# A change to a kernel

A Trainium2 kernel in Tile for eight cores. Each change is traced through the code before it is run; then its result is given, and at the end why.

## The inputs

From the reference program:

~~~python
kernel_name = 'mk_decoder_preln_d1_seqx_r8_d90bc3'
~~~

The reference program's inputs, by name, type and shape, before any split over the cores:

~~~text
x: bfloat16 [64, 64, 128]
ctx_1024: bfloat16 [64, 64, 128]
L0_attn_W_DQ: bfloat16 [128, 32]
L0_attn_b_DQ: bfloat16 [32]
L0_attn_W_UQ: bfloat16 [32, 1024]
L0_attn_b_UQ: bfloat16 [1024]
L0_attn_W_DKV: bfloat16 [128, 32]
L0_attn_b_DKV: bfloat16 [32]
L0_attn_W_UK: bfloat16 [32, 1024]
L0_attn_b_UK: bfloat16 [1024]
L0_attn_W_UV: bfloat16 [32, 1024]
L0_attn_b_UV: bfloat16 [1024]
L0_attn_W_QR: bfloat16 [32, 256]
L0_attn_b_QR: bfloat16 [256]
L0_attn_W_KR: bfloat16 [128, 32]
L0_attn_b_KR: bfloat16 [32]
L0_attn_W_O: bfloat16 [1024, 128]
L0_attn_b_O: bfloat16 [128]
L0_xattn_Wg: bfloat16 [128, 8]
L0_xattn_bg: bfloat16 [8]
L0_xattn_W1: bfloat16 [8, 128, 512]
L0_xattn_b1: bfloat16 [8, 512]
L0_xattn_W2: bfloat16 [8, 512, 128]
L0_xattn_b2: bfloat16 [8, 128]
L0_ffn_gate_w: bfloat16 [32, 128]
L0_ffn_gate_bias: bfloat16 [32]
L0_ffn_w_gate: bfloat16 [32, 64, 128]
L0_ffn_w_up: bfloat16 [32, 64, 128]
L0_ffn_w_down: bfloat16 [32, 128, 64]
L0_ffn_sh_gate: bfloat16 [128, 128]
L0_ffn_sh_up: bfloat16 [128, 128]
L0_ffn_sh_down: bfloat16 [128, 128]
~~~

## The kernel

This version passes the check below.

~~~python
import math
from concourse import bass, mybir
from concourse.libnrt import PhysicalAddress, logical_to_physical_core_id, get_dma_mask_from_physical
BF = mybir.dt.bfloat16
HF = mybir.dt.float16
F32 = mybir.dt.float32
ALU = mybir.AluOpType
ACTF = mybir.ActivationFunctionType
AX = mybir.AxisListType
ET = mybir.EngineType
ROWS = (("core_a", "core_b", "hbm"), None, None)
NG = 2
TG = 512 // NG
JT = TG // 128
NB = TG // 64
NBP = NB // 2
PB = 64 // JT
def input_shard_spec():
    return {"x": ROWS, "ctx_1024": ROWS}
def bc(ap, dim, n):
    shape = list(ap.shape)
    shape[dim] = n
    return ap.broadcast_to(shape)
class Sched:
    HOP = 0.17
    LOOK = 0.3
    warm_until = 0.0
    warm = None
    def __init__(self, banks):
        self.free = {"pe": 0.0, "act": 0.0, "dve": 0.0, "pool": 0.0}
        self.queued = dict.fromkeys(self.free, 0.0)
        self.events = {}
        self.banks = [0.0] * banks
        self.chains = []
        self.order = 0
    def spawn(self, prio, gen, urgent=False):
        c = {"p": (prio, self.order), "g": gen, "t": 0.0, "r": None, "k": None, "u": urgent}
        self.order += 1
        self.chains.append(c)
        self.step(c, None)
    def step(self, c, value):
        while True:
            try:
                r = c["g"].send(value)
            except StopIteration:
                self.chains.remove(c)
                return
            value = None
            if r[0] == "set":
                self.events[r[1]] = c["t"]
                continue
            if r[0] == "free":
                self.banks.append(c["t"])
                continue
            c["r"], c["k"] = r, None
            return
    def ready(self, c):
        r = c["r"]
        if r[0] == "until":
            if any(e not in self.events for e in r[1:]):
                return None
            return max([c["t"]] + [self.events[e] for e in r[1:]])
        if r[0] == "bank":
            if len(self.banks) < r[1]:
                return None
            return max(c["t"], sorted(self.banks)[r[1] - 1])
        return c["t"]
    def run(self):
        while self.chains:
            moved = True
            while moved:
                moved = False
                for c in sorted(self.chains, key=lambda c: c["p"]):
                    if c["r"][0] == "until":
                        t = self.ready(c)
                        if t is not None:
                            c["t"] = t
                            self.step(c, None)
                            moved = True
            cand = []
            for c in sorted(self.chains, key=lambda c: c["p"]):
                r = c["r"]
                if r[0] == "until":
                    continue
                if r[0] == "bank":
                    t = self.ready(c)
                    if t is None:
                        continue
                    cand.append((max(t, self.free["pe"]), c))
                else:
                    if c["k"] is None:
                        opts = r[0] if isinstance(r[0], dict) else {r[0]: r[1]}
                        bias = r[1] if isinstance(r[0], dict) and r[1] else {}
                        c["k"], c["c"] = min(opts.items(), key=lambda o: max(
                            c["t"], self.free[o[0]] + self.queued[o[0]]) + o[1] + bias.get(o[0], 0.0))
                        self.queued[c["k"]] += c["c"]
                    cand.append((max(c["t"], self.free[c["k"]]), c))
            assert cand, [(c["p"], c["r"]) for c in self.chains]
            best = None
            for start, c in cand:
                if best is not None and start >= best[0] - 1e-9:
                    continue
                if c["k"] is not None and any(
                        y["u"] and y["k"] == c["k"] and y["p"] < c["p"] and start < sy < start + min(self.LOOK, c["c"] - 0.05)
                        for sy, y in cand):
                    continue
                best = (start, c)
            start, c = best
            if c["r"][0] == "bank":
                k = sorted(self.banks)[:c["r"][1]]
                for x in k:
                    self.banks.remove(x)
                c["t"] = max([c["t"]] + k)
                self.step(c, None)
                continue
            if c["k"] == "pe" and self.free["pe"] < self.warm_until:
                while start - self.free["pe"] > 0.25:
                    self.warm()
                    self.free["pe"] += 0.22
                start = max(start, self.free["pe"])
            e, cost = c["k"], c["c"]
            self.queued[e] -= cost
            self.free[e] = start + cost
            c["t"] = start + cost + self.HOP
            self.step(c, e)
def kernel(tc, ins, outs):
    nc = tc.nc
    A = lambda n: ins["L0_attn_" + n]
    X = lambda n: ins["L0_xattn_" + n]
    F = lambda n: ins["L0_ffn_" + n]
    out = outs[0]
    xv = ins["x"][:].flatten_outer_dims().rearrange("(g p j) d -> g p j d", g=NG, p=128)
    cv = ins["ctx_1024"][:].flatten_outer_dims().rearrange("(g p j) d -> g p j d", g=NG, p=128)
    of = out[:].flatten_outer_dims().rearrange("(r g p j) d -> r g p j d", r=8, g=NG, p=128)
    sync, act, dve, pool, pe = nc.sync, nc.scalar, nc.vector, nc.gpsimd, nc.tensor
    with (
        tc.sbuf_pool(name="const", bufs=1) as cst,
        tc.sbuf_pool(name="work", bufs=2) as wk,
        tc.psum_pool(name="psum", bufs=6) as psp,
        tc.psum_pool(name="accp", bufs=2) as accp,
    ):
        act.preload_act_table_set("natural_log_exp_and_others")
        zeros = cst.tile([128, 512], BF, name="zeros")
        dve.memset(zeros[:], 0.0)
        idb = cst.tile([128, 128], BF, name="idb")
        idh = cst.tile([128, 128], HF, name="idh")
        for t in (idh, idb):
            dve.memset(t[:], 0.0)
            pool.affine_select(out=t[:], in_=t[:], compare_op=ALU.not_equal, fill=1.0, base=0,
                               pattern=[[-1, 128]], channel_multiplier=1)
        ones = cst.tile([1, 256], BF, name="ones")
        dve.memset(ones[:], 1.0)
        kz = [cst.tile([128, 2, TG], HF, name=f"kz{g}") for g in range(NG)]
        cq = [cst.tile([33, TG], HF, name=f"cq{g}") for g in range(NG)]
        ckz = [cst.tile([128, NBP, 2, 32], HF, name=f"ckz{g}") for g in range(NG)]
        for g in range(NG):
            dve.memset(kz[g][64:128, 0, :], 0.0)
            dve.memset(kz[g][0:64, 1, :], 0.0)
            dve.memset(ckz[g][64:128, :, 0, :], 0.0)
            dve.memset(ckz[g][0:64, :, 1, :], 0.0)
            dve.memset(cq[g][32:33, :], 1.0)
        bones = cst.tile([128, 2, 32], BF, name="bones")
        dve.memset(bones[:], 0.0)
        dve.memset(bones[0:64, 0, :], 1.0)
        dve.memset(bones[64:128, 1, :], 1.0)
        x_all = cst.tile([128, NG, JT, 128], BF, name="x_all")
        x_sb = [x_all[:, g] for g in range(NG)]
        sync.dma_start(out=x_all[:], in_=xv.rearrange("g p j d -> p g j d"))
        stack = cst.tile([98, 1024], BF, name="stack")
        sync.dma_start(out=stack[0:32, :], in_=A("W_UQ")[:, :])
        sync.dma_start(out=stack[32:33, :], in_=A("b_UQ")[:].unsqueeze(0))
        sync.dma_start(out=stack[33:65, :], in_=A("W_UK")[:, :])
        sync.dma_start(out=stack[65:97, :], in_=A("W_UV")[:, :])
        sync.dma_start(out=stack[97:98, :], in_=A("b_UV")[:].unsqueeze(0))
        wcat = cst.tile([128, 4, 32], BF, name="wcat")
        wdq = cst.tile([128, 32], BF, name="wdq")
        sync.dma_start(out=wcat[:, 0, :], in_=A("W_DKV")[:, :])
        sync.dma_start(out=wcat[:, 1, :], in_=A("W_KR")[:, :])
        sync.dma_start(out=wdq[:], in_=A("W_DQ")[:, :])
        rowb = cst.tile([1, 160], BF, name="rowb")
        pool.dma_start(out=rowb[:, 0:32], in_=A("b_DKV")[:].unsqueeze(0))
        pool.dma_start(out=rowb[:, 32:64], in_=A("b_KR")[:].unsqueeze(0))
        pool.dma_start(out=rowb[:, 128:160], in_=A("b_DQ")[:].unsqueeze(0))
        wg = cst.tile([128, 8], BF, name="wg")
        pool.dma_start(out=wg[:], in_=X("Wg")[:, :])
        bg = cst.tile([128, 8], BF, name="bg")
        gb = cst.tile([128, 32], BF, name="gb")
        pool.dma_start(out=bg[:], in_=bc(X("bg")[:].unsqueeze(0), 0, 128))
        pool.tensor_copy(wcat[:, 2:4, :], wcat[:, 0:2, :])
        pool.tensor_copy(rowb[:, 64:128], rowb[:, 0:64])
        qr = cst.tile([33, 8, 32], BF, name="qr")
        sync.dma_start(out=qr[0:32], in_=A("W_QR")[:, :].rearrange("c (h r) -> c h r", h=8))
        sync.dma_start(out=qr[32:33], in_=A("b_QR")[:].rearrange("(o h r) -> o h r", o=1, h=8))
        c_sb = cst.tile([128, NG, JT, 128], BF, name="c")
        sync.dma_start(out=c_sb[:], in_=cv.rearrange("g p j d -> p g j d"))
        pool.dma_start(out=gb[:], in_=bc(F("gate_bias")[:].unsqueeze(0), 0, 128))
        wo = cst.tile([128, 8, 128], BF, name="wo")
        sync.dma_start(out=wo[:], in_=A("W_O")[:, :].rearrange("(h d) o -> d h o", h=8))
        bo = cst.tile([128, 128], BF, name="bo")
        sync.dma_start(out=bo[:], in_=bc(A("b_O")[:].unsqueeze(0), 0, 128))
        w1 = cst.tile([127, 8, 512], BF, name="w1")
        w1r = cst.tile([127, 8, 512], BF, name="w1r")
        for q in range(2):
            es_ = slice(4 * q, 4 * q + 4)
            sync.dma_start(out=w1[:, es_, :], in_=X("W1")[es_, 0:127].rearrange("e d f -> d e f"))
        w1p = cst.tile([128, 8, 512], HF, name="w1p")
        pool.dma_start(out=w1p[127:128], in_=X("b1")[:, :].unsqueeze(0))
        b2 = cst.tile([8, 128], BF, name="b2")
        gwn = cst.tile([32, 128], BF, name="gwn")
        w2 = cst.tile([128, 8, 4, 128], BF, name="w2")
        w2v = X("W2")[:].rearrange("e (p q) d -> p e q d", q=4)
        wgn = cst.tile([128, 17, 128], BF, name="wgn")
        wun = cst.tile([128, 17, 128], BF, name="wun")
        wdn = cst.tile([128, 17, 128], BF, name="wdn")
        cdr = nc.dram_tensor("cdr", [8, 512], HF)
        for q in range(2):
            es_ = slice(4 * q, 4 * q + 4)
            sync.dma_start(out=w1r[:, es_, :], in_=bc(X("W1")[es_, 127:128].rearrange("e d f -> d e f"), 0, 127))
        sync.dma_start(out=b2[:], in_=X("b2")[:, :])
        sync.dma_start(out=gwn[:], in_=F("gate_w")[:, :])
        def ffn_load(t, n, s):
            sync.dma_start(out=t[:, 0:16, :], in_=F(n)[:].rearrange("e i h -> (e i) h").rearrange("(p k) h -> p k h", k=16))
            sync.dma_start(out=t[:, 16, :], in_=F(s)[:, :])
        ffn_load(wgn, "w_gate", "sh_gate")
        def late_loads_b():
            sync.dma_start(out=cdr[:, :], in_=cT1[:])
            for g in range(NG):
                sync.dma_start(out=w2[:, 4 * g:4 * g + 4], in_=w2v[:, 4 * g:4 * g + 4])
                sync.dma_start(out=cB[:, :, TG * g:TG * g + TG], in_=bc(cdr[:, TG * g:TG * g + TG].unsqueeze(0), 0, 128))
            ffn_load(wun, "w_up", "sh_up")
            sync.dma_start(
                out=wdn[:, 0:16, :].rearrange("p k h -> p (k h)").rearrange("p (e i) -> p e i", e=32),
                in_=F("w_down")[:].rearrange("e h i -> h e i"))
            sync.dma_start(out=wdn[:, 16, :], in_=F("sh_down")[:, :])
        gm = cst.tile([33, 8, 64], HF, name="gm")
        pool.tensor_copy(gm[:, :, 32:64], qr[:])
        gbx = cst.tile([128, 32], F32, name="gbx")
        pool.tensor_scalar(gbx[:], gb[:], 2.0, 1.0, ALU.mult, ALU.add)
        nhalf = cst.tile([128, JT], F32, name="nhalf")
        dve.memset(nhalf[:], -0.5)
        def bank(dt=F32, n=512):
            return psp.tile([128, n], dt, name="ps")
        S = Sched(6)
        th = cst.tile([128, 8, 98], BF, name="th")
        uvo = cst.tile([128, 2, 128], HF, name="uvo")
        y0 = cst.tile([128, 128], F32, name="y0")
        xpy = [cst.tile([128, JT, 128], F32, name=f"xpy{g}") for g in range(NG)]
        xT1, xT3 = ([cst.tile([128, TG], HF, name=f"xT{i}_{g}") for g in range(NG)] for i in (1, 3))
        ENG = {"act": act, "dve": dve, "pool": pool}
        def copy(e, out, in_):
            (act.copy if e == "act" else dve.tensor_copy)(out, in_)
        def fold_T():
            yield ("until", "stack")
            yield ("bank", 1)
            pt = bank(BF, 1024)
            ptv = pt[:, 0:784].rearrange("p (h c) -> p h c", h=8)
            yield ("pe", 0.35)
            for h in range(8):
                pe.transpose(ptv[:, h, :], stack[:, 128 * h:128 * h + 128], idb[0:98, 0:98])
            e = yield ({"act": 0.7, "dve": 0.47}, 0)
            copy(e, th[:], ptv)
            yield ("free",)
            yield ("set", "th")
        def fold_gm():
            yield ("until", "th", "qr")
            yield ("bank", 1)
            pa = bank()
            yield ("pe", 0.22)
            for h in range(8):
                pe.matmul(pa[0:33, 32 * h:32 * h + 32], lhsT=th[:, h, 0:33], rhs=th[:, h, 33:65], start=True, stop=True)
            e = yield ({"act": 0.27, "dve": 0.33}, 0)
            copy(e, gm[:, :, 0:32], pa[0:33, 0:256].rearrange("p (h c) -> p h c", h=8))
            yield ("free",)
            yield ("set", "gm")
        def fold_uvo():
            yield ("until", "th", "wo")
            yield ("bank", 1)
            pu = bank()
            yield ("pe", 0.53)
            for hh in range(2):
                for hp in range(4):
                    h = 2 * hp + hh
                    pe.matmul(pu[32 * hp:32 * hp + 32, 128 * hh:128 * hh + 128], lhsT=th[:, h, 65:97], rhs=wo[:, h, :],
                              start=True, stop=True, tile_position=(0, 32 * hp))
            yield ("act", 0.27)
            act.copy(uvo[:], pu[:, 0:256].rearrange("p (a o) -> p a o", a=2))
            yield ("free",)
            yield ("set", "uvo")
        def fold_y0():
            yield ("until", "th", "wo")
            yield ("bank", 1)
            py = bank()
            yield ("pe", 0.53)
            for h in range(8):
                pe.matmul(py[:, 0:128], lhsT=bc(th[:, h, 97:98], 1, 128), rhs=wo[:, h, :], start=(h == 0), stop=(h == 7))
            yield ("dve", 0.2)
            dve.tensor_tensor(y0[:], py[:, 0:128], bo[:], ALU.add)
            yield ("free",)
            for g in range(NG):
                yield ("pool", 0.63)
                pool.tensor_tensor(xpy[g][:], x_sb[g], bc(y0[:].unsqueeze(1), 1, JT), ALU.add)
                yield ("set", ("xpy", g))
        xh2 = [cst.tile([128, JT, 128], HF, name=f"xh2_{g}") for g in range(NG)]
        for g in range(NG):
            pool.memset(xh2[g][:, :, 127:128], 1.0)
        xs = [cst.tile([128, 8, TG], HF, name=f"xs{g}") for g in range(NG)]
        cB = cst.tile([128, 8, 512], HF, name="cB")
        cT1 = cst.tile([8, 512], HF, name="cT1")
        def layernorm_T(g, n, src, dst, batch_major=False, on_pool=False):
            yield ("until", ("ln", n, g))
            st = wk.tile([128, JT, 6], F32, name="st")
            mv = wk.tile([128, JT, 2], F32, name="mv")
            rs = wk.tile([128, JT], F32, name="rs")
            xh = xh2[g] if n == 2 else wk.tile([128, JT, 128], HF, name="xh")
            w = 127 if n == 2 else 128
            yield ("dve", 0.41)
            for j in range(JT):
                dve.bn_stats(st[:, j, :], src[:, j, :])
            yield ("dve", 0.2)
            for j in range(JT):
                dve.bn_aggr(mv[:, j, :], st[:, j, :])
            if on_pool:
                yield ("pool", 0.95)
                pool.tensor_scalar(rs[:], mv[:, :, 1], 1e-5, None, ALU.add)
                pool.tensor_tensor(rs[:], rs[:], nhalf[:], ALU.pow)
            else:
                yield ("act", 0.1)
                act.activation(rs[:], mv[:, :, 1], ACTF.Ln, bias=1e-5)
                yield ("act", 0.1)
                act.activation(rs[:], rs[:], ACTF.Exp, scale=-0.5)
            yield ("set", ("rstd", n, g))
            yield ("dve", 0.51)
            for j in range(JT):
                dve.tensor_scalar(xh[:, j, 0:w], src[:, j, 0:w], mv[:, j, 0:1], rs[:, j:j + 1], ALU.subtract, ALU.mult)
            yield ("bank", 1)
            pt = bank(HF, 1024)
            yield ("pe", 0.14)
            for j in range(JT):
                pe.transpose(pt[:, 128 * j:128 * j + 128], xh[:, j, :], idh[:])
            if n == 2:
                yield ("until", ("cB", g))
                for e0, m in ((0, 1), (1, 1), (2, 2), (4, 2), (6, 2)):
                    yield ("dve", 0.065 + 0.135 * m)
                    dve.tensor_tensor(xs[g][:, e0:e0 + m, :], bc(pt[:, 0:TG].unsqueeze(1), 1, m),
                                      cB[:, e0:e0 + m, TG * g:TG * g + TG], ALU.mult)
                    for e in range(e0, e0 + m):
                        yield ("set", ("xs", g, e))
                yield ("free",)
                return
            xT = dst[g]
            e = yield ({"act": 0.27, "dve": 0.2}, 0)
            if batch_major:
                copy(e, xT[:].rearrange("q (b j p) -> q j b p", b=NB, j=JT),
                     pt[:, 0:TG].rearrange("q (j b p) -> q j b p", j=JT, b=NB))
            else:
                copy(e, xT[:], pt[:, 0:TG])
            yield ("free",)
            yield ("set", ("xT", n, g))
        NJ = NG * JT
        def ctx_gate():
            yield ("until", "c", "wg")
            cj = c_sb[:].rearrange("p g j d -> p (g j) d")
            yield ("bank", 1)
            pt = bank(BF, 1024)
            yield ("pe", 0.27)
            for j in range(NJ):
                pe.transpose(pt[:, 128 * j:128 * j + 128], cj[:, j, :], idb[:])
            cT = wk.tile([128, 512], BF, name="cT", bufs=1)
            e = yield ({"act": 0.48, "dve": 0.33}, 0)
            copy(e, cT[:], pt[:, 0:512])
            yield ("free",)
            yield ("bank", 1)
            pl = bank()
            yield ("pe", 0.27)
            for j in range(NJ):
                pe.matmul(pl[:, 8 * j:8 * j + 8], lhsT=cT[:, 128 * j:128 * j + 128], rhs=wg[:], start=True, stop=True)
            lg = wk.tile([128, NJ, 8], F32, name="lg", bufs=1)
            m8 = wk.tile([128, NJ, 8], F32, name="m8", bufs=1)
            d = wk.tile([128, NJ, 8], F32, name="gd", bufs=1)
            sel = wk.tile([128, NJ, 8], F32, name="gsel", bufs=1)
            sm = wk.tile([128, NJ], F32, name="gsm", bufs=1)
            yield ("dve", 0.1)
            dve.tensor_tensor(lg[:], pl[:, 0:8 * NJ].rearrange("p (j e) -> p j e", j=NJ),
                              bc(bg[:].unsqueeze(1), 1, NJ), ALU.add)
            yield ("free",)
            yield ("dve", 0.31)
            for j in range(NJ):
                dve.max(m8[:, j, :], lg[:, j, :])
            yield ("dve", 0.1)
            dve.tensor_tensor(d[:], lg[:], bc(m8[:, :, 0:1], 2, 8), ALU.subtract)
            yield ("act", 0.12)
            act.activation(d[:], d[:], ACTF.Exp)
            yield ("dve", 0.1)
            dve.tensor_tensor(sel[:], lg[:], bc(m8[:, :, 1:2], 2, 8), ALU.is_ge)
            yield ("dve", 0.1)
            dve.tensor_tensor(d[:], d[:], sel[:], ALU.mult)
            yield ("dve", 0.1)
            dve.tensor_reduce(sm[:], d[:], axis=AX.X, op=ALU.add)
            yield ("dve", 0.1)
            dve.reciprocal(sm[:], sm[:])
            dh = wk.tile([128, NJ, 8], HF, name="gdh", bufs=1)
            yield ("dve", 0.1)
            dve.tensor_tensor(dh[:], d[:], bc(sm[:].unsqueeze(2), 2, 8), ALU.mult)
            yield ("bank", 1)
            pc = bank(HF, 1024)
            yield ("pe", 0.27)
            for j in range(NJ):
                pe.transpose(pc[0:8, 128 * j:128 * j + 128], dh[:, j, :], idh[:])
            e = yield ({"act": 0.48, "dve": 0.33}, 0)
            copy(e, cT1[:], pc[0:8, 0:512])
            yield ("free",)
            yield ("set", "cT")
            late_loads_b()
        HPB = 512 // TG
        SC = 1.0 / math.sqrt(160.0)
        x1 = [cst.tile([128, JT, 128], F32, name=f"x1_{g}") for g in range(NG)]
        qs = [cst.tile([128, 4, TG], HF, name=f"q{g}") for g in range(NG)]
        mxs = [cst.tile([128, NB, 4], BF, name=f"mx{g}") for g in range(NG)]
        es = [cst.tile([128, NBP, 4, 2, 64], BF, name=f"e{g}") for g in range(NG)]
        zns = [cst.tile([128, 2 * JT, NB, PB], HF, name=f"zn{g}") for g in range(NG)]
        rbs = [cst.tile([128, 512], F32, name=f"rb{g}") for g in range(NG)]
        def proj_k(g):
            yield ("until", ("xT", 1, g), "wcat", "rowb")
            yield ("bank", 1)
            pk = bank()
            yield ("pe", 0.27)
            pe.matmul(pk[:, 0:TG], lhsT=wcat[:], rhs=xT1[g][:], start=True, stop=False)
            pe.matmul(pk[:, 0:TG], lhsT=rowb[:, 0:128], rhs=ones[:, 0:TG], start=False, stop=True)
            e = yield ({"act": 0.53, "dve": 0.66}, 0)
            copy(e, kz[g][0:64, 0, :], pk[0:64, 0:TG])
            copy(e, kz[g][64:128, 1, :], pk[64:128, 0:TG])
            yield ("free",)
            yield ("set", ("kz", g))
        def proj_q(g):
            yield ("until", ("xT", 1, g), "wcat", "rowb")
            yield ("bank", 1)
            pq = bank()
            yield ("pe", 0.27)
            pe.matmul(pq[0:32, 0:TG], lhsT=wdq[:], rhs=xT1[g][:], start=True, stop=False)
            pe.matmul(pq[0:32, 0:TG], lhsT=rowb[:, 128:160], rhs=ones[:, 0:TG], start=False, stop=True)
            e = yield ({"act": 0.27, "dve": 0.33}, 0)
            copy(e, cq[g][0:32, :], pq[0:32, 0:TG])
            yield ("free",)
            yield ("set", ("cq", g))
        def proj_n(g):
            yield ("until", ("xT", 1, g), "wcat", "rowb")
            yield ("bank", 1)
            pn = bank()
            yield ("pe", 0.11)
            for bp in range(NBP):
                pe.matmul(pn[:, 32 * bp:32 * bp + 32], lhsT=xT1[g][:, 128 * bp:128 * bp + 128], rhs=wcat[:, 0, :],
                          start=True, stop=False)
                pe.matmul(pn[:, 32 * bp:32 * bp + 32], lhsT=ones[:, 0:128], rhs=rowb[:, 0:32],
                          start=False, stop=True)
            pnv = pn[:, 0:32 * NBP].rearrange("p (b c) -> p b c", b=NBP)
            e = yield ({"act": 0.22, "dve": 0.27}, 0)
            for b2 in range(2):
                r = slice(64 * b2, 64 * b2 + 64)
                copy(e, ckz[g][r, :, b2, :], pnv[r])
            yield ("free",)
            yield ("set", ("ckz", g))
        def qproj(g, i):
            yield ("until", ("cq", g), "gm")
            yield ("bank", 1)
            ps = bank()
            yield ("pe", 0.27)
            for u in range(HPB):
                hp = i * HPB + u
                pe.matmul(ps[:, TG * u:TG * u + TG], lhsT=gm[:, 2 * hp:2 * hp + 2, :], rhs=cq[g][:], start=True, stop=True)
            e = yield ({"act": 0.48, "dve": 0.6}, 0)
            copy(e, qs[g][:, i * HPB:(i + 1) * HPB, :], ps[:].rearrange("p (u t) -> p u t", u=HPB))
            yield ("free",)
            yield ("set", ("q", g, i))
        def score(g, bp):
            yield ("until", ("kz", g), ("q", g, 0), ("q", g, 1))
            yield ("bank", 1)
            ps = bank()
            psv = ps[:].rearrange("p (b h t) -> p b h t", b=2, h=4)
            yield ("pe", 0.53)
            for b2 in range(2):
                b = 2 * bp + b2
                for hp in range(4):
                    for hh in range(2):
                        pe.matmul(psv[64 * hh:64 * hh + 64, b2, hp, :], lhsT=qs[g][:, hp, 64 * b:64 * b + 64],
                                  rhs=kz[g][:, hh, 64 * b:64 * b + 64], start=True, stop=True,
                                  tile_position=(0, 64 * hh))
            yield ("dve", 0.6)
            dve.tensor_reduce(mxs[g][:, 2 * bp:2 * bp + 2, :], psv, axis=AX.X, op=ALU.max, negate=True)
            yield ("free",)
            yield ("set", ("mx", g, bp))
        def score_T(g, bp):
            yield ("until", ("mx", g, bp))
            yield ("bank", 1)
            ps = bank()
            psv = ps[:].rearrange("p (h a s) -> p h a s", h=4, a=2)
            yield ("pe", 1.06)
            for b2 in range(2):
                b = 2 * bp + b2
                for hh in range(2):
                    pe.matmul(psv[64 * b2:64 * b2 + 64, :, hh, :], lhsT=kz[g][:, hh, 64 * b:64 * b + 64],
                              rhs=qs[g][:, :, 64 * b:64 * b + 64], start=(hh == 0), stop=False,
                              tile_position=(0, 64 * b2), skip_group_check=True)
            for b2 in range(2):
                for hp in range(4):
                    pe.matmul(ps[64 * b2:64 * b2 + 64, 128 * hp:128 * hp + 128],
                              lhsT=bc(mxs[g][:, 2 * bp + b2, hp:hp + 1], 1, 64), rhs=idb[:],
                              start=False, stop=(hp == 3), tile_position=(0, 64 * b2), skip_group_check=True)
            yield ("act", 0.48)
            act.activation(es[g][:, bp], psv, ACTF.Exp, scale=SC)
            yield ("free",)
            yield ("set", ("e", g, bp))
        def weighted(g, lhs, out):
            for b in range(NB):
                if b % 2 == 0:
                    yield ("until", ("e", g, b // 2))
                    yield ("pe", 0.53)
                for hp in range(4):
                    pe.matmul(out[32 * hp:32 * hp + 32, b], lhsT=lhs(b), rhs=es[g][:, b // 2, hp],
                              start=True, stop=True, tile_position=(0, 32 * hp))
        def wsum(g):
            yield ("until", ("e", g, 0))
            yield ("bank", 1)
            pr = bank()
            yield from weighted(g, lambda b: bones[:, b % 2, :], pr[:].rearrange("p (b a s) -> p b a s", b=4, a=2))
            yield ("act", 0.48)
            act.activation(rbs[g][:], pr[:], ACTF.Ln)
            yield ("free",)
            yield ("act", 0.52)
            act.activation(rbs[g][:], rbs[g][:], ACTF.Exp, scale=-1.0)
            yield ("set", ("rb", g))
        def wval(g):
            yield ("until", ("e", g, 0), ("ckz", g))
            yield ("bank", 1)
            pz = bank()
            yield from weighted(g, lambda b: ckz[g][:, b // 2, b % 2, :], pz[:].rearrange("p (b a s) -> p b a s", b=4, a=2))
            yield ("until", ("rb", g))
            yield ("dve", 0.6)
            dve.tensor_tensor(zns[g][:].rearrange("p c b t -> p b c t"),
                              pz[:].rearrange("p (b c t) -> p b c t", b=4, c=2 * JT),
                              rbs[g][:].rearrange("p (b c t) -> p b c t", b=4, c=2 * JT), ALU.mult)
            yield ("free",)
            yield ("set", ("zn", g))
        def oproj(g):
            yield ("until", ("zn", g), "uvo", ("xpy", g))
            yield ("bank", 1)
            pyy = bank()
            yield ("pe", 0.27)
            for j in range(JT):
                for hh in range(2):
                    pe.matmul(pyy[:, 128 * j:128 * j + 128], lhsT=zns[g][:, hh * JT + j].rearrange("p b t -> p (b t)"),
                              rhs=uvo[:, hh, :], start=(hh == 0), stop=(hh == 1))
            yield ("dve", 0.34)
            dve.tensor_tensor(x1[g][:], pyy[:, 0:TG].rearrange("p (j d) -> p j d", j=JT), xpy[g][:], ALU.add)
            yield ("free",)
            yield ("set", ("ln", 2, g))
        x2 = [cst.tile([128, JT, 128], F32, name=f"x2_{g}") for g in range(NG)]
        w1v = w1p[:].rearrange("d e (p q) -> d e p q", q=4)
        accs = {}
        count = {}
        def fold_w1(e0):
            yield ("until", ("w1", e0 // 4), ("xpy", 1))
            yield ("pool", 2.2)
            pool.tensor_tensor(w1p[0:127, e0:e0 + 2, :], w1[:, e0:e0 + 2, :], w1r[:, e0:e0 + 2, :], ALU.subtract)
            yield ("set", ("w1p", e0))
        def moe1_init(g):
            yield ("until", "cT", "b2", ("xs", g, 0))
            acc = accs[1, g] = accp.tile([128, 512], F32, name="acc")
            yield ("pe", 0.14)
            for j in range(JT):
                pe.matmul(acc[:, 128 * j:128 * j + 128], lhsT=cT1[:, TG * g + 128 * j:TG * g + 128 * j + 128], rhs=b2[:],
                          start=(j == 0), stop=False, skip_group_check=True)
            yield ("set", ("acc1", g))
        def moe1_item(g, i):
            x, q0 = i // 2, 2 * (i % 2)
            yield ("until", ("xs", g, x), ("w1p", x - x % 2))
            yield ("bank", 1)
            ps = bank()
            yield ("pe", 0.265)
            for u in range(2):
                pe.matmul(ps[:, TG * u:TG * u + TG], lhsT=w1v[:, x, :, q0 + u], rhs=xs[g][:, x, :], start=True, stop=True)
            hr = wk.tile([128, 2 * TG], HF, name="hr", bufs=12)
            e = yield ({"act": 0.48, "dve": 0.6}, 0)
            if e == "dve":
                dve.tensor_scalar(hr[:], ps[:], 0.0, None, ALU.max)
            else:
                act.activation(hr[:], ps[:], ACTF.Relu)
            yield ("free",)
            yield ("until", ("acc1", g), ("w2", x // 4))
            yield ("pe", 0.265)
            acc = accs[1, g]
            count[1, g] = count.get((1, g), 0) + 1
            last = count[1, g] == 16
            for u in range(2):
                for j in range(JT):
                    pe.matmul(acc[:, 128 * j:128 * j + 128], lhsT=hr[:, TG * u + 128 * j:TG * u + 128 * j + 128],
                              rhs=w2[:, x, q0 + u, :], start=False, stop=last, skip_group_check=True)
            if last:
                yield ("dve", 0.34)
                dve.tensor_tensor(x2[g][:], acc[:, 0:TG].rearrange("p (j d) -> p j d", j=JT), x1[g][:], ALU.add)
                yield ("set", ("ln", 3, g))
        wgT = cst.tile([128, 17, 128], BF, name="wgT")
        wuT = cst.tile([128, 17, 128], BF, name="wuT")
        wdT = cst.tile([128, 17, 128], BF, name="wdT")
        gwT = cst.tile([128, 32], BF, name="gwT")
        def ffn_weights(n, k0):
            src, dst = ((wgn, wgT), (wun, wuT), (wdn, wdT))[n]
            yield ("until", ("wgn", "wun", "wdn")[n])
            ks = range(k0, min(k0 + 4, 17))
            m = len(ks)
            yield ("bank", 1)
            pt = bank(BF, 1024)
            for k in ks:
                if k == k0:
                    yield ("pe", 0.066 * m)
                if n == 2 and k < 16:
                    v = src[:, 0:16, :].rearrange("p k h -> p (k h)").rearrange("p (c k) -> p c k", k=16)[:, :, k]
                else:
                    v = src[:, k, :]
                pe.transpose(pt[:, 128 * (k - k0):128 * (k - k0) + 128], v, idb[:])
            e = yield ({"act": 0.05 + 0.107 * m, "dve": 0.065 + 0.067 * m}, 0)
            copy(e, dst[:, k0:k0 + m, :].rearrange("p k h -> p (k h)"), pt[:, 0:128 * m])
            yield ("free",)
            yield ("set", ("fw", n, k0))
        def gate_weight():
            yield ("until", "gw")
            yield ("bank", 1)
            pt = bank(BF, 1024)
            yield ("pe", 0.07)
            pe.transpose(pt[:, 0:32], gwn[:], idb[0:32, 0:32])
            e = yield ({"act": 0.08, "dve": 0.1}, 0)
            copy(e, gwT[:], pt[:, 0:32])
            yield ("free",)
            yield ("set", "gwT")
        ob = [cst.tile([128, JT, 128], BF, name=f"ob{g}") for g in range(NG)]
        c2 = [cst.tile([128, TG], BF, name=f"c2_{g}") for g in range(NG)]
        def silu_table():
            yield ("until", ("rstd", 3, 0))
            yield ("act", 1.28)
            act.preload_act_table_set("silu_and_others")
            yield ("set", "silu")
        def router(g):
            T = lambda shape, n: wk.tile([128] + shape, F32, name=n)
            fl = lambda t: t[:].rearrange("p j e -> p (j e)")
            yield ("until", ("xT", 3, g), "gwT")
            xT = xT3[g]
            yield ("bank", 1)
            pl = bank()
            yield ("pe", 0.1)
            for j in range(JT):
                pe.matmul(pl[:, 32 * j:32 * j + 32], lhsT=xT[:, 128 * j:128 * j + 128], rhs=gwT[:], start=True, stop=True)
            yield ("until", "silu")
            s = T([JT, 32], "rs_s")
            yield ("act", 0.11)
            act.activation(s[:], pl[:, 0:32 * JT].rearrange("p (j e) -> p j e", j=JT), ACTF.Tanh, scale=0.5)
            yield ("free",)
            sb = T([JT, 32], "rs_b")
            yield ("dve", 0.14)
            dve.tensor_tensor(sb[:], s[:], bc(gbx[:].unsqueeze(1), 1, JT), ALU.add)
            pr = sb[:].rearrange("p j (h two) -> p (j h) two", two=2)
            m, s2 = T([JT * 16], "rs_m"), T([JT * 16], "rs_s2")
            yield ("dve", 0.2)
            dve.tensor_tensor(m[:], pr[:, :, 0], pr[:, :, 1], ALU.max)
            dve.tensor_tensor(s2[:], pr[:, :, 0], pr[:, :, 1], ALU.add)
            mv_ = m[:].rearrange("p (g two) -> p g two", two=2)
            sv_ = s2[:].rearrange("p (g two) -> p g two", two=2)
            g1, g2 = T([JT, 8], "rs_g1"), T([JT, 8], "rs_g2")
            yield ("dve", 0.17)
            dve.tensor_tensor(fl(g1), mv_[:, :, 0], mv_[:, :, 1], ALU.add)
            dve.tensor_tensor(fl(g2), sv_[:, :, 0], sv_[:, :, 1], ALU.max)
            yield ("dve", 0.09)
            dve.tensor_tensor(g1[:], g1[:], g2[:], ALU.max)
            m8 = T([JT, 8], "rs_m8")
            yield ("dve", 0.15)
            for j in range(JT):
                dve.max(m8[:, j, :], g1[:, j, :])
            gk = T([JT, 8], "rs_gk")
            yield ("dve", 0.09)
            dve.tensor_tensor(gk[:], g1[:], bc(m8[:, :, 3:4], 2, 8), ALU.is_ge)
            mk = T([JT, 32], "rs_mk")
            yield ("dve", 0.14)
            dve.tensor_tensor(mk[:].rearrange("p j (g f) -> p (j g) f", f=4), sb[:].rearrange("p j (g f) -> p (j g) f", f=4),
                              bc(fl(gk).unsqueeze(2), 2, 4), ALU.mult)
            t8, mr = T([JT, 8], "rs_t8"), T([JT, 32], "rs_mr")
            yield ("dve", 0.2)
            for j in range(JT):
                dve.max(t8[:, j, :], mk[:, j, :])
            yield ("dve", 0.2)
            for j in range(JT):
                dve.match_replace(mr[:, j, :], t8[:, j, :], mk[:, j, :], -1e30)
            s1 = T([JT, 32], "rs_s1")
            yield ("dve", 0.1)
            dve.tensor_scalar(s1[:], s[:], 1.0, None, ALU.add)
            w = T([JT, 32], "rs_w")
            yield ("dve", 0.14)
            dve.scalar_tensor_tensor(w[:], mr[:], -1e29, s1[:], ALU.is_lt, ALU.mult)
            sm = T([JT], "rs_sm")
            yield ("dve", 0.14)
            dve.tensor_reduce(sm[:], w[:], axis=AX.X, op=ALU.add)
            yield ("dve", 0.08)
            dve.tensor_scalar(sm[:], sm[:], 2e-20, 0.4, ALU.add, ALU.mult)
            yield ("dve", 0.08)
            dve.reciprocal(sm[:], sm[:])
            cw = wk.tile([128, JT, 32, 4], BF, name="rs_cw")
            yield ("dve", 0.34)
            dve.tensor_tensor(cw[:], bc(w[:].unsqueeze(3), 3, 4), bc(bc(sm[:].unsqueeze(2).unsqueeze(3), 2, 32), 3, 4), ALU.mult)
            yield ("bank", 1)
            pc = bank()
            yield ("pe", 0.14)
            for j in range(JT):
                pe.matmul(pc[:, 128 * j:128 * j + 128], lhsT=cw[:, j].rearrange("p e r -> p (e r)"), rhs=idb[:],
                          start=True, stop=True)
            e = yield ({"act": 0.27, "dve": 0.33}, 0)
            copy(e, c2[g][:], pc[:, 0:TG])
            yield ("free",)
            yield ("set", ("c2", g))
        def moe2_item(g, i):
            ks = (16,) if i == 8 else (2 * i, 2 * i + 1)
            yield ("until", ("xT", 3, g), *[("fw", n, 4 * (ks[0] // 4)) for n in range(2)])
            m = len(ks) * TG
            f = len(ks) / 2
            yield ("bank", 2)
            pg, pu = bank(), bank()
            for t, wT in ((pg, wgT), (pu, wuT)):
                yield ("pe", 0.265 * f)
                for u, k in enumerate(ks):
                    pe.matmul(t[:, TG * u:TG * u + TG], lhsT=wT[:, k, :], rhs=xT3[g][:], start=True, stop=True)
            yield ("until", "silu")
            sg = wk.tile([128, 2 * TG], BF, name="sg", bufs=6)
            yield ("act", 0.05 + 0.427 * f)
            act.activation(sg[:, 0:m], pg[:, 0:m], ACTF.Silu)
            yield ("free",)
            hu = wk.tile([128, 2 * TG], BF, name="hu", bufs=12)
            if S.free["act"] + S.queued["act"] + 0.15 < S.free["dve"] + S.queued["dve"]:
                us = wk.tile([128, 2 * TG], BF, name="us", bufs=6)
                yield ("act", 0.05 + 0.427 * f)
                act.copy(us[:, 0:m], pu[:, 0:m])
                yield ("free",)
                yield ("dve", 0.07 + 0.267 * f)
                dve.tensor_tensor(hu[:, 0:m], us[:, 0:m], sg[:, 0:m], ALU.mult)
            else:
                yield ("dve", 0.07 + 0.533 * f)
                dve.tensor_tensor(hu[:, 0:m], pu[:, 0:m], sg[:, 0:m], ALU.mult)
                yield ("free",)
            hd = hu
            if i < 8:
                yield ("until", ("c2", g))
                hd = wk.tile([128, 2 * TG], BF, name="hd", bufs=10)
                e = yield ({"dve": 0.335, "pool": 1.11}, {"pool": -0.6})
                ENG[e].tensor_tensor(
                    hd[:].rearrange("p (u t) -> p u t", u=2), hu[:].rearrange("p (u t) -> p u t", u=2),
                    bc(c2[g][:].unsqueeze(1), 1, 2), ALU.mult)
            yield ("until", ("fw", 2, 4 * (ks[0] // 4)))
            yield ("pe", 0.265 * f)
            first = (2, g) not in accs
            if first:
                accs[2, g] = accp.tile([128, 512], F32, name="acc")
            acc = accs[2, g]
            count[2, g] = count.get((2, g), 0) + 1
            last = count[2, g] == 9
            for u, k in enumerate(ks):
                for j in range(JT):
                    pe.matmul(acc[:, 128 * j:128 * j + 128], lhsT=hd[:, TG * u + 128 * j:TG * u + 128 * j + 128],
                              rhs=wdT[:, k, :], start=(first and u == 0 and j == 0), stop=last, skip_group_check=True)
            if last:
                yield ("dve", 0.34)
                dve.tensor_tensor(ob[g][:], acc[:, 0:TG].rearrange("p (j d) -> p j d", j=JT), x2[g][:], ALU.add)
        def compute():
            arrive = {"stack": 12.9, "wcat": 13.9, "rowb": 13.6, "qr": 14.6, "c": 15.2, "wg": 15.0, "wo": 17.3,
                      ("w1", 0): 21.7, ("w1", 1): 23.3, "b2": 24.0, "gw": 24.0, ("w2", 0): 27.0, ("cB", 0): 29.0, ("w2", 1): 30.5,
                      ("cB", 1): 32.0, "wgn": 25.1, "wun": 33.9, "wdn": 37.0}
            for n, t in arrive.items():
                S.events[n] = t
            for g in range(NG):
                S.events["ln", 1, g] = 11.0
            S.free = {"pe": 13.9, "act": 10.1, "dve": 10.8, "pool": 13.8}
            pw = accp.tile([128, 512], F32, name="acc")
            def warm():
                pe.matmul(pw[:], lhsT=zeros[:, 0:128], rhs=zeros[:], start=True, stop=True, skip_group_check=True)
            for _ in range(11):
                warm()
            S.warm, S.warm_until = warm, 20.0
            for g in range(NG):
                o = 10 * g
                S.spawn(10 + o, layernorm_T(g, 1, x_sb[g], xT1, batch_major=True))
                S.spawn(11 + o, proj_q(g))
                S.spawn(12 + o, proj_k(g))
                S.spawn(13 + o, proj_n(g))
                for i in range(4 // HPB):
                    S.spawn(14 + o, qproj(g, i))
                for bp in range(NBP):
                    S.spawn(15 + o, score(g, bp))
                for bp in range(NBP):
                    S.spawn(14.5 + o, score_T(g, bp))
                S.spawn(14.2 + o, wsum(g))
                S.spawn(14.1 + o, wval(g))
                S.spawn(14.0 + o, oproj(g))
                S.spawn(9 + o, layernorm_T(g, 2, x1[g], None), urgent=(g == 0))
            S.spawn(9.5, fold_T())
            S.spawn(9.6, fold_gm())
            S.spawn(30, fold_uvo())
            S.spawn(31, fold_y0())
            S.spawn(9.8, ctx_gate())
            for e0 in (0, 2, 4, 6):
                S.spawn(31.5, fold_w1(e0))
            for g in range(NG):
                S.spawn(32 + g, moe1_init(g))
                for i in range(16):
                    S.spawn(40 + 20 * g + i, moe1_item(g, i))
                S.spawn(38 + g, layernorm_T(g, 3, x2[g], xT3, on_pool=(g == 1)), urgent=(g == 1))
                S.spawn(38 + g, router(g), urgent=(g == 1))
                for i in (8, 0, 1, 2, 3, 4, 5, 6, 7) if g == 0 else range(9):
                    S.spawn(80 + 20 * g + i, moe2_item(g, i))
            S.spawn(37, silu_table())
            S.spawn(37, gate_weight())
            for n in range(3):
                for k0 in (0, 4, 8, 12, 16):
                    S.spawn(58 + n if n < 2 else 70, ffn_weights(n, k0))
            S.run()
        every = cst.tile([128, 8, NG, JT, 128], BF, name="every")
        with tc.collective(replica_groups=[list(range(8))], shared_outs=[every[:]], sems=NG) as cc:
            with tc.manual_schedule(engines={ET.PE, ET.Activation, ET.DVE, ET.Pool, ET.SP}):
                compute()
            for arm in tc.SwitchCoreId([ET.Pool, ET.SP], n=128):
                rank = arm.logical % 8
                phys = lambda r: logical_to_physical_core_id(arm.logical - rank + r, arm.node_id_4)
                root = phys(0)
                if rank == 0:
                    inc = sum(bin(get_dma_mask_from_physical(phys(r), root)).count("1") for r in range(1, 8))
                    for g in range(NG):
                        sync.dma_start(out=of[0, g], in_=ob[g][:])
                    cc.wait_entry_barrier(synchronizes=[every[:]])
                    for g in range(NG):
                        cc.wait_inc(cc.sems[g], inc, acquire=[every[:, :, g]])
                        sync.dma_start(out=of[1:8, g].rearrange("r p j d -> p r j d"), in_=every[:, 1:8, g])
                else:
                    pa = PhysicalAddress.from_phys(root, node_id=arm.node_id_4)
                    for g in range(NG):
                        cc.remote_dma(every[:, rank, g], ob[g][:], remote_sem=cc.sems[g], pid=pa.pnc, routing_id=pa.rid,
                                      dma_engine_mask=get_dma_mask_from_physical(arm.pa.phys, root))
~~~

## The check

Each version is built for the chip and then run in the instruction-level simulator with its race detector on. The run must end, and the outputs must be finite and agree with the reference within bounds. A version can fail by a data race, a semaphore race, a deadlock, NaN or inf, wrong values, a read of memory that it has not written, or a refusal by the build. The simulator fills memory that was never written with NaN and refuses most reads of bytes that still belong to an earlier tile. Tile gives a tile its slot at its first write; tiles of one tag take their slots in the order in which the code first writes them, while other ready work may be reordered; a deadlock over slots is found when the kernel is built. The race detector takes semaphore waits and drains, with what follows from them, as order. Queue order serves between TensorE's matmuls and transposes, except in the row-tile case below; on another engine it does not order a compute instruction's write after an earlier compute instruction's read, whatever the distance. It also counts as data races, when nothing orders them, two engines on one PSUM bank and 32-partition quadrant, reads included; two matmuls from different row tiles of one tiling mode into one bank and quadrant; and two Pool instructions in which different Q7 cores both read or both write the same 16 partitions, the cores being counted from each operand's start partition. A wait on an engine's compute instruction covers its earlier compute instructions. Most reads of SBUF or PSUM bytes last written under another tensor's name are refused, padding included.

## Change 1, to the kernel above

~~~diff
--- before.py
+++ after.py
@@ -159,10 +159,6 @@
             dve.memset(ckz[g][64:128, :, 0, :], 0.0)
             dve.memset(ckz[g][0:64, :, 1, :], 0.0)
             dve.memset(cq[g][32:33, :], 1.0)
-        bones = cst.tile([128, 2, 32], BF, name="bones")
-        dve.memset(bones[:], 0.0)
-        dve.memset(bones[0:64, 0, :], 1.0)
-        dve.memset(bones[64:128, 1, :], 1.0)
         x_all = cst.tile([128, NG, JT, 128], BF, name="x_all")
         x_sb = [x_all[:, g] for g in range(NG)]
         sync.dma_start(out=x_all[:], in_=xv.rearrange("g p j d -> p g j d"))
@@ -415,10 +411,8 @@
         SC = 1.0 / math.sqrt(160.0)
         x1 = [cst.tile([128, JT, 128], F32, name=f"x1_{g}") for g in range(NG)]
         qs = [cst.tile([128, 4, TG], HF, name=f"q{g}") for g in range(NG)]
-        mxs = [cst.tile([128, NB, 4], BF, name=f"mx{g}") for g in range(NG)]
-        es = [cst.tile([128, NBP, 4, 2, 64], BF, name=f"e{g}") for g in range(NG)]
+        es = [cst.tile([128, NBP, 4, 2, 64], HF, name=f"e{g}") for g in range(NG)]
         zns = [cst.tile([128, 2 * JT, NB, PB], HF, name=f"zn{g}") for g in range(NG)]
-        rbs = [cst.tile([128, 512], F32, name=f"rb{g}") for g in range(NG)]
         def proj_k(g):
             yield ("until", ("xT", 1, g), "wcat", "rowb")
             yield ("bank", 1)
@@ -485,59 +479,47 @@
                                   rhs=kz[g][:, hh, 64 * b:64 * b + 64], start=True, stop=True,
                                   tile_position=(0, 64 * hh))
             yield ("dve", 0.6)
-            dve.tensor_reduce(mxs[g][:, 2 * bp:2 * bp + 2, :], psv, axis=AX.X, op=ALU.max, negate=True)
-            yield ("free",)
-            yield ("set", ("mx", g, bp))
-        def score_T(g, bp):
-            yield ("until", ("mx", g, bp))
-            yield ("bank", 1)
-            ps = bank()
-            psv = ps[:].rearrange("p (h a s) -> p h a s", h=4, a=2)
-            yield ("pe", 1.06)
-            for b2 in range(2):
-                b = 2 * bp + b2
-                for hh in range(2):
-                    pe.matmul(psv[64 * b2:64 * b2 + 64, :, hh, :], lhsT=kz[g][:, hh, 64 * b:64 * b + 64],
-                              rhs=qs[g][:, :, 64 * b:64 * b + 64], start=(hh == 0), stop=False,
-                              tile_position=(0, 64 * b2), skip_group_check=True)
-            for b2 in range(2):
-                for hp in range(4):
-                    pe.matmul(ps[64 * b2:64 * b2 + 64, 128 * hp:128 * hp + 128],
-                              lhsT=bc(mxs[g][:, 2 * bp + b2, hp:hp + 1], 1, 64), rhs=idb[:],
-                              start=False, stop=(hp == 3), tile_position=(0, 64 * b2), skip_group_check=True)
-            yield ("act", 0.48)
-            act.activation(es[g][:, bp], psv, ACTF.Exp, scale=SC)
+            mx = wk.tile([128, 2, 4], F32, name="mx", bufs=4)
+            dve.tensor_reduce(mx[:], psv, axis=AX.X, op=ALU.max)
+            yield ("dve", 0.6)
+            d = wk.tile([128, 4, 2, 64], F32, name="sd", bufs=4)
+            dve.tensor_tensor(d[:].rearrange("p h b t -> p b h t"), psv, bc(mx[:].unsqueeze(3), 3, 64), ALU.subtract)
+            yield ("free",)
+            yield ("act", 0.52)
+            e = wk.tile([128, 8, 64], HF, name="se", bufs=4)
+            act.activation(e[:], d[:].rearrange("p h b t -> p (h b) t"), ACTF.Exp, scale=SC)
+            sm = wk.tile([128, 8], F32, name="ssm", bufs=4)
+            yield ("dve", 0.6)
+            dve.tensor_reduce(sm[:], e[:], axis=AX.X, op=ALU.add)
+            ri = wk.tile([128, 8], HF, name="sri", bufs=4)
+            yield ("dve", 0.13)
+            dve.reciprocal(ri[:], sm[:])
+            en = wk.tile([128, 8, 64], HF, name="sen", bufs=4)
+            eng = yield ({"dve": 0.335, "pool": 1.1}, 0)
+            ENG[eng].tensor_tensor(en[:], e[:], bc(ri[:].unsqueeze(2), 2, 64), ALU.mult)
+            yield ("bank", 1)
+            pt = bank(HF, 1024)
+            yield ("pe", 0.27)
+            for hp in range(4):
+                pe.transpose(pt[:, 128 * hp:128 * hp + 128], en[:, 2 * hp:2 * hp + 2, :].rearrange("p b t -> p (b t)"), idh[:])
+            eng = yield ({"act": 0.48, "dve": 0.33}, 0)
+            copy(eng, es[g][:, bp].rearrange("p h a s -> p (h a s)"), pt[:, 0:512])
             yield ("free",)
             yield ("set", ("e", g, bp))
-        def weighted(g, lhs, out):
+        def wval(g):
+            yield ("until", ("e", g, 0), ("ckz", g))
+            yield ("bank", 1)
+            pz = bank()
+            out = pz[:].rearrange("p (b a s) -> p b a s", b=4, a=2)
             for b in range(NB):
                 if b % 2 == 0:
                     yield ("until", ("e", g, b // 2))
                     yield ("pe", 0.53)
                 for hp in range(4):
-                    pe.matmul(out[32 * hp:32 * hp + 32, b], lhsT=lhs(b), rhs=es[g][:, b // 2, hp],
+                    pe.matmul(out[32 * hp:32 * hp + 32, b], lhsT=ckz[g][:, b // 2, b % 2, :], rhs=es[g][:, b // 2, hp],
                               start=True, stop=True, tile_position=(0, 32 * hp))
-        def wsum(g):
-            yield ("until", ("e", g, 0))
-            yield ("bank", 1)
-            pr = bank()
-            yield from weighted(g, lambda b: bones[:, b % 2, :], pr[:].rearrange("p (b a s) -> p b a s", b=4, a=2))
-            yield ("act", 0.48)
-            act.activation(rbs[g][:], pr[:], ACTF.Ln)
-            yield ("free",)
-            yield ("act", 0.52)
-            act.activation(rbs[g][:], rbs[g][:], ACTF.Exp, scale=-1.0)
-            yield ("set", ("rb", g))
-        def wval(g):
-            yield ("until", ("e", g, 0), ("ckz", g))
-            yield ("bank", 1)
-            pz = bank()
-            yield from weighted(g, lambda b: ckz[g][:, b // 2, b % 2, :], pz[:].rearrange("p (b a s) -> p b a s", b=4, a=2))
-            yield ("until", ("rb", g))
-            yield ("dve", 0.6)
-            dve.tensor_tensor(zns[g][:].rearrange("p c b t -> p b c t"),
-                              pz[:].rearrange("p (b c t) -> p b c t", b=4, c=2 * JT),
-                              rbs[g][:].rearrange("p (b c t) -> p b c t", b=4, c=2 * JT), ALU.mult)
+            eng = yield ({"act": 0.48, "dve": 0.6}, 0)
+            copy(eng, zns[g][:].rearrange("p c b t -> p b c t"), pz[:].rearrange("p (b c t) -> p b c t", b=4, c=2 * JT))
             yield ("free",)
             yield ("set", ("zn", g))
         def oproj(g):
@@ -789,9 +771,6 @@
                     S.spawn(14 + o, qproj(g, i))
                 for bp in range(NBP):
                     S.spawn(15 + o, score(g, bp))
-                for bp in range(NBP):
-                    S.spawn(14.5 + o, score_T(g, bp))
-                S.spawn(14.2 + o, wsum(g))
                 S.spawn(14.1 + o, wval(g))
                 S.spawn(14.0 + o, oproj(g))
                 S.spawn(9 + o, layernorm_T(g, 2, x1[g], None), urgent=(g == 0))
~~~

### Trace

1. Hunks, in order.
 - Hunk 1 removes `bones` (128 B per partition) and its three memsets.
 - Hunk 2 removes `mxs` and `rbs`, and makes `es` HF in place of BF with the same shape [128, 2, 4, 2, 64].
 - Hunk 3 rewrites `score` as max, subtract, Exp, sum, reciprocal, multiply, four transposes and a copy. It uses new `wk` tags `mx`, `sd`, `se`, `ssm`, `sri`, `sen` (4 bufs each) and a second `ps` bank. It deletes `score_T`, `weighted` and `wsum`, and `wval` now copies `pz` to `zns` without a multiply.
 - Hunk 4 removes the spawns of `score_T` and `wsum`.

2. Does a removed name survive? `bones`, `rbs` and event `("rb", g)` were used only by `wsum` and `wval`; `mxs` and `("mx", g, bp)` only by `score` and `score_T`. The new `wval` waits on `("e", g, 0)`, `("ckz", g)` and `("e", g, b // 2)`. `score` sets `("e", g, bp)` for bp = 0 and 1. No wait lost its setter.

3. Are the indices of the score block right? TG = 256, JT = 2, NB = 4, NBP = 2, PB = 32.
 - The matmuls put query s of half hh on partition 64·hh+s, with free order (b, h, t) of 2×4×64.
 - `tensor_reduce` over X gives `mx` [128, 2, 4], one maximum per (b, h) row over the 64 keys.
 - `bc(mx[:].unsqueeze(3), 3, 64)` is [128, 2, 4, 64], matching `psv`.
 - `d` is stored as (h, b, t) and written through `"p h b t -> p b h t"`, so each value lands at its own (h, b, t).
 - `"p (h b) t"` merges adjacent dims, so row 2·hp+b of `e` is head pair hp, batch b.

4. Does the transpose restore the layout of `es`? For hp = 0 it takes rows 0 and 1 of `en`, for hp = 2 rows 4 and 5, for hp = 3 rows 6 and 7. Each is a [128, 128] block with free index 64·b+t. Its output has partition 64·b+t and column 128·hp+64·hh+s. The copy goes to `es[g][:, bp].rearrange("p h a s -> p (h a s)")`, so h = hp, a = hh. The removed `score_T` wrote `psv[64 * b2 + t, hp, hh, s]`, the same place. The layout agrees.

5. Is the arithmetic the same softmax? Formerly `wval` multiplied by the reciprocal of the sum over t of exp(SC·(s−max)). Now `en` is e times 1/sum before the value product, which is linear, so only rounding differs. The largest e is 1 and the sum lies in [1, 64], so `ri` lies in [1/64, 1], well inside fp16's normal range. d ≤ 0, so Exp cannot overflow. The former maximum was rounded to BF and now is exact in F32. No NaN source or large error appears.

6. The new `wval` matmul: `ckz[g][:, b // 2, b % 2, :]` is HF and `es` is HF. For b = 0, rows 64..127 of `ckz[..., 0, :]` are zero by memset, so only batch 0's keys count; for b = 3, rows 0..63 of `[..., 1, :]` are zero. `es` is written whole for each bp: 512 columns, 128 partitions. Output [32 partitions, 128 columns] per (b, hp) fills 4×128 columns in four quadrants. The copy uses the same `zns` and `pz` views as the removed multiply. The result is right.

7. Operands.
 - Subtract: one PSUM input (`psv`) and `mx` in SBUF; the Trainium skill's PSUM page allows one PSUM tensor input on VectorE.
 - Exp reads SBUF F32 and writes SBUF HF.
 - The sum writes F32 `sm`, so accumulation is not low-precision; `ri` in HF is the output of an elementwise reciprocal, not of an accumulation.
 - The multiply that may go to `pool` has `en`, `e`, `ri` in SBUF only.
 - Transposes: HF in, HF identity `idh`, HF `pt`, 128 even columns each, so pairs are aligned words.
 - `pt` is [128, 1024] HF, 2 KiB, one bank.
All are legal.

8. Is anything read before it is written, or under another tile's name? `mx`, `d`, `e`, `sm`, `ri`, `en` and `pt[:, 0:512]` are written whole before the read that follows in the same generator. Four score chains exist (2 g × 2 bp) and each tag has 4 bufs, so no slot is ever reused. That also closes slot deadlock on the new tags.

9. Bank tokens. `score` emits the reduce and the subtract, both reading `psv`, then `("free",)`; freeing follows the last reader. Its second bank is freed after the copy from `pt`. Could the six tokens be exhausted? `wval(0)` and `wval(1)` can each hold one while waiting for `("e", g, 1)`; formerly `wsum` held two more in the same wait. Four tokens remain for scores, which hold none while waiting for an event. `router` and `moe2_item` hold banks until `"silu"`, whose generator needs no bank and waits on `("rstd", 3, 0)`, set before `xT3` of group 0. No cycle.

10. Races. `psv` is read by VectorE alone, after the matmuls. `pt` is written by TensorE and read by one engine. Tile tracks the tile accesses and emits the waits, also for reduce → subtract and sum → reciprocal on one VectorE queue. The score and value matmuls use column tiles with all 128 contraction rows, and the transposes the full array, so no two row tiles meet in a bank. Pool's `en`, `e` and `ri` all start at partition 0, as Pool's other operands here do, except the `idb`/`idh` selects, also at 0; cores map to the same 16 partitions. No `("bank", …)` shares a bank between tiles.

11. Space. Added: `sd` 8192, `se` 4096, `sen` 4096, and `mx`, `ssm`, `sri` about 320 B: about 16.7 KB. Removed: 4096 + 64 + 128. The `cst` tiles come to roughly 123.6 KB, the old `wk` tags to roughly 55 KB (`hr` 12288, `hu` 12288, `hd` 10240, `sg` and `us` 6144 each). The sum is about 195 to 196 KB against about 213 KB usable, a margin above 5 KiB.

12. Knock-on order. Different costs move the emission order of later items; can `hr` (12 slots) be overrun? Group 0's `xs` waits on `("cB", 0)` at 29.0, after `("w2", 0)` at 27.0; only the 8 items with x ≥ 4 can stall to 30.5. Group 1 starts after 32.0. So about 8 outstanding. `hd` stalls at most 8 per group against 10. `hu`, `sg` and `us` depend on the emulated schedule, which cannot be fully run by hand. This is a remaining small risk of a build-time slot deadlock.

13. ACT tables: `silu_table` waits on `("rstd", 3, 0)`, long after the attention Exp of group 0; the ScalarE compiler places loads where needed, by the Trainium skill's ScalarE page, so a late group 1 Exp would cost time only.

14. Weighing: no fault was found. The riskiest new access is the transposed copy into `es`, closed by `en[:, 2 * hp:2 * hp + 2, :]` giving (b t) partitions in step 4. The residue is the shifted schedule of step 12. The forecast is a pass.

Verdict before the run: it passes the check (chance of passing: 87 in 100).

### Result

The version was refused by the build.

~~~text
ValueError: Not accumulating in float32! This might be a precision bug. Fix or silence `with nc.allow_low_precision(reason=...):`
~~~

## Trying a fix

The message says that an instruction does not accumulate in float32; it names neither line nor tile. The matmul results go to F32 banks, and the transposes have HF forms that the unchanged kernel already builds. The new sum writes `sm`, which is F32, from `e`. The next line, `dve.reciprocal(ri[:], sm[:])`, writes `ri`, which the change declares as HF. Every older `dve.reciprocal` writes an F32 `sm`, and the older `tensor_reduce` with max into BF `mxs` built. So the HF output of the reciprocal is the likely fault: the build asks for float32 there too, though step 7 took it as exempt. A repair can give the reciprocal an F32 output. Declaring `sri` as F32 does that; `en` stays HF, rounded once after the multiply.

~~~diff
--- before.py
+++ after.py
@@ -492,5 +492,5 @@
             yield ("dve", 0.6)
             dve.tensor_reduce(sm[:], e[:], axis=AX.X, op=ALU.add)
-            ri = wk.tile([128, 8], HF, name="sri", bufs=4)
+            ri = wk.tile([128, 8], F32, name="sri", bufs=4)
             yield ("dve", 0.13)
             dve.reciprocal(ri[:], sm[:])
~~~

With `ri` in F32 both the sum and the reciprocal write float32, and the only narrow results left in the chain are elementwise or transposes. The tag `sri` grows by 64 bytes per partition at most, against a margin of about 17 KB. The multiply mixes HF and F32 inputs, which the engines convert. What remains is that the message may mean the HF input of the sum, and that the shifted emission order may deadlock slots of `hu` or `sg`. Chance of passing: 79 in 100.

The patched version passed the check.

The run confirms that the F32 `sri` tile clears the refusal, and that the HF `e` may feed the sum; the patched version was not run on a chip. The patch cures the fault for the check: it changes what the reciprocal writes, and the check stays on. It gives up only the fp16 storage of `ri`, 64 bytes per partition at most. No other printed `dve.reciprocal` needs mending.

## Why change 1 failed

The rule that decides the case comes from the message and the run together: the builder's float32 check covers the output of a VectorE `reciprocal`, although the instruction adds nothing up along a row. Before the change, both VectorE reciprocals wrote F32 in place, `dve.reciprocal(sm[:], sm[:])`, and the softmax reciprocal was a ScalarE `Exp` with `scale=-1.0` into the F32 tile `rbs`.

On a chip. The build refuses this version, so no program exists and nothing reaches a chip.

The trace in hindsight. Step 7 went wrong. It says "`ri` in HF is the output of an elementwise reciprocal, not of an accumulation" and "All are legal". It looked at the very line, then assumed that the low-precision check covers only instructions that sum. The printed code gave a warning, though not the rule: `ctx_gate` keeps its reciprocal in F32 and narrows only afterwards, in the multiply into `dh`. The patched version follows that pattern, with `en` as the first HF result after the reciprocal. Step 14 ranked the copy into `es` as riskier.

Step 5's range for `ri` is right, but it bears on values, not on the build. The slot deadlock that step 12 feared did not come about in the patched version, whose emission order and costs are those of the failing one.

To carry over. When a change gives a VectorE `reciprocal` a 16-bit output tile, expect the builder's float32 check to refuse it as it would a sum, even where the value range makes fp16 adequate; keep the reciprocal in F32 and narrow in the multiply that follows.
